# A change to a kernel

A Trainium2 kernel in Tile for eight cores. Each change is traced through the code before it is run; then its result is given, and at the end why.

## The inputs

From the reference program:

~~~python
kernel_name = 'mk_adj_preln_d1_adj_r2_91aaea'
~~~

The reference program's inputs, by name, type and shape, before any split over the cores:

~~~text
x: bfloat16 [32, 256, 128]
adj: bfloat16 [32, 256, 256]
L0_gnn_w_se: bfloat16 [3, 128]
L0_gnn_b_se: bfloat16 [3]
L0_gnn_conv1_w: bfloat16 [128, 128, 1]
L0_gnn_bn1_g: bfloat16 [128]
L0_gnn_bn1_b: bfloat16 [128]
L0_gnn_bn1_m: bfloat16 [128]
L0_gnn_bn1_v: bfloat16 [128]
L0_gnn_conv2_w: bfloat16 [128, 128, 17]
L0_gnn_bn2_g: bfloat16 [128]
L0_gnn_bn2_b: bfloat16 [128]
L0_gnn_bn2_m: bfloat16 [128]
L0_gnn_bn2_v: bfloat16 [128]
L0_gnn_w_msg: bfloat16 [128, 128]
L0_gnn_b_msg: bfloat16 [128]
L0_gnn_w_ih: bfloat16 [384, 256]
L0_gnn_b_ih: bfloat16 [384]
L0_gnn_w_hh: bfloat16 [384, 128]
L0_gnn_b_hh: bfloat16 [384]
~~~

## The kernel

This version passes the check below.

~~~python
from concourse import mybir
from concourse.libnrt import logical_to_physical_core_id, PhysicalAddress
from concourse.replica_groups import get_dma_mask_from_physical
N_CORES = 8
BF = mybir.dt.bfloat16
F32 = mybir.dt.float32
ACT = mybir.ActivationFunctionType
ALU = mybir.AluOpType
EPS = 1e-5
NG = 4
PADW = 272
TAPS = 17
ZW = 32
W8 = ("core_a", "core_b", "hbm")
def input_shard_spec():
    return {"x": (W8, None, None), "adj": (W8, None, None)}
def kernel(tc, ins, outs):
    nc = tc.nc
    out = outs[0]
    x, adj = ins["x"], ins["adj"]
    PE, A, V, G, S = nc.tensor, nc.scalar, nc.vector, nc.gpsimd, nc.sync
    def inp(name):
        return ins["L0_gnn_" + name]
    def col(ap, t=None):
        if t is None:
            return ap[:].rearrange("(p o) -> p o", o=1)
        return ap[:].rearrange("(t p) -> p t", p=128)
    with (
        tc.sbuf_pool(name="const", bufs=1) as const,
        tc.psum_pool(name="psum", bufs=8) as psum,
        tc.manual_schedule(),
    ):
        def sb(shape, name, dt=BF):
            return const.tile(shape, dt, name=name)
        def bank(shape, dt=F32):
            return psum.tile(shape, dt, name="bank", tag="bank")
        ident = sb([128, 128], "ident")
        e0 = sb([128, 128], "e0")
        warm = sb([128, 512], "warm")
        x_nat = sb([128, NG, 2, 128], "x_nat")
        adj_nat = sb([128, NG, 2, 256], "adj_nat")
        w2n = sb([128, 128, TAPS], "w2n")
        w2s = sb([128, 128, TAPS], "w2s")
        w2t = sb([128, TAPS, 128], "w2t")
        wc1 = sb([128, 128], "wc1")
        wmg = sb([128, 128], "wmg")
        wse = sb([3, 128], "wse")
        wc1t = sb([128, 128], "wc1t")
        wmgt = sb([128, 128], "wmgt")
        wset = sb([128, 2, 3], "wset")
        wih = sb([128, 3, 256], "wih")
        whh = sb([128, 3, 128], "whh")
        wiht = sb([128, 6, 128], "wiht")
        whht = sb([128, 3, 128], "whht")
        bn = [sb([128, 4], "bnp%d" % i) for i in range(2)]
        rsd = [sb([128, 1], "rsd%d" % i, F32) for i in range(2)]
        bsc = [sb([128, 1], "bsc%d" % i, F32) for i in range(2)]
        bsh = [sb([128, 1], "bsh%d" % i, F32) for i in range(2)]
        bih = sb([128, 3], "bih")
        bhh = sb([128, 3], "bhh")
        brz = sb([128, 2], "brz", F32)
        bhn = sb([128, 1], "bhn", F32)
        bnn = sb([128, 1], "bnn", F32)
        bms = sb([128, 131], "bms")
        junk = sb([1, 8], "junk", F32)
        eps = sb([128, 1], "eps", F32)
        h0 = sb([128, NG, PADW], "h0")
        h1 = sb([128, NG, PADW], "h1")
        hn = sb([128, NG, 2, 128], "hn")
        Z = sb([128, 2, (NG + 1) * ZW], "Z")
        sp = sb([128, 2, NG, 3], "sp", F32)
        sq = sb([128, 2, NG], "sq", F32)
        ab = sb([128, 2, 256], "ab")
        recv = sb([128, N_CORES, NG, 256], "recv")
        ob = sb([128, NG, 2, 128], "ob")
        def xh(g0):
            return x[g0:g0 + 2].rearrange("g (p c) d -> p g c d", c=2)
        def ah(g0):
            return adj[g0:g0 + 2].rearrange("g (p c) m -> p g c m", c=2)
        w2d = inp("conv2_w")
        S.dma_start(x_nat[:, 0:2], xh(0))
        A.dma_start(wc1[:], inp("conv1_w")[:].rearrange("o i k -> o (i k)"))
        S.dma_start(w2n[:, 0:64], w2d[:, 0:64])
        A.dma_start(bn[1][:, 0:1], col(inp("bn2_v")))
        S.dma_start(bn[1][:, 1:2], col(inp("bn2_g")))
        A.dma_start(w2n[:, 64:128], w2d[:, 64:128])
        S.dma_start(x_nat[:, 2:4], xh(2))
        S.dma_start(wmg[:], inp("w_msg")[:])
        S.dma_start(wse[:], inp("w_se")[:])
        S.dma_start(adj_nat[:, 0:2], ah(0))
        S.dma_start(adj_nat[:, 2:4], ah(2))
        S.dma_start(wih[:], inp("w_ih")[:].rearrange("(t p) i -> p t i", p=128))
        S.dma_start(whh[:], inp("w_hh")[:].rearrange("(t p) i -> p t i", p=128))
        V.memset(warm[:], 0.0)
        V.memset(junk[:], 0.0)
        V.memset(eps[:], EPS)
        V.memset(ident[:], 1.0)
        V.memset(e0[:], 0.0)
        V.memset(e0[0:1, :], 1.0)
        V.memset(bms[:], 0.0)
        for t in (h0, h1):
            V.memset(t[:, :, 0:8], 0.0)
            V.memset(t[:, :, 264:272], 0.0)
        V.memset(Z[:], 0.0)
        zv = Z[:].rearrange("p c (g k) -> p c g k", k=ZW)[:, :, 0:NG]
        V.memset(zv[:, :, :, 18:20], -1.0)
        A.activation(junk[:], junk[:], ACT.Sqrt)
        for k, nm in enumerate("vgmb"):
            G.dma_start(bn[0][:, k:k + 1], col(inp("bn1_" + nm)))
        G.affine_select(
            out=ident[:], in_=ident[:], pattern=[[-1, 128]], compare_op=ALU.is_equal,
            fill=0.0, base=0, channel_multiplier=1,
        )
        wps = bank([128, 512])
        for _ in range(15):
            PE.matmul(wps[:], warm[:, 0:128], warm[:], start=True, stop=True)
        def ln_stats(hf):
            st = sb([128, 4, 6], "st%d" % hf, F32)
            mv = sb([128, 4, 2], "mv%d" % hf, F32)
            xs = x_nat[:, 2 * hf:2 * hf + 2].rearrange("p g c d -> p (g c) d")
            for k in range(4):
                V.bn_stats(st[:, k], xs[:, k])
            for k in range(4):
                V.bn_aggr(mv[:, k], st[:, k])
            return mv
        def ln_rstd(hf, mv):
            rs = sb([128, 4], "rs%d" % hf, F32)
            sd = sb([128, 4], "sd%d" % hf, F32)
            A.activation(sd[:], mv[:, :, 1], ACT.Sqrt, bias=eps[:])
            V.reciprocal(rs[:], sd[:])
            return rs
        def ln_norm(hf, mv, rs, k):
            V.tensor_scalar(hn[:, 2 * hf + k // 2, k % 2], x_nat[:, 2 * hf + k // 2, k % 2],
                            mv[:, k, 0:1], rs[:, k:k + 1], ALU.subtract, ALU.mult)
        def bn_rstd(i):
            sd = sb([128, 1], "bsd%d" % i, F32)
            A.activation(sd[:], bn[i][:, 0:1], ACT.Sqrt, bias=eps[:])
            V.reciprocal(rsd[i][:], sd[:])
        def bn_scale(i):
            V.tensor_tensor(bsc[i][:], rsd[i][:], bn[i][:, 1:2], ALU.mult)
        def bn_shift(i):
            tmp = sb([128, 1], "bnt%d" % i, F32)
            V.tensor_tensor(tmp[:], bsc[i][:], bn[i][:, 2:3], ALU.mult)
            V.tensor_tensor(bsh[i][:], bn[i][:, 3:4], tmp[:], ALU.subtract)
        def h_tr(ps, g):
            for c in range(2):
                PE.transpose(ps[:, g % 2, c], hn[:, g, c], ident[:])
        def h_relu(ps, g):
            A.activation(h0[:, g, 8:264].rearrange("d (p c) -> d c p", c=2), ps[:, g % 2], ACT.Relu)
        mv0 = ln_stats(0)
        bn_rstd(1)
        rs0 = ln_rstd(0, mv0)
        G.dma_start(bms[0:1, 128:131], inp("b_se")[:].rearrange("(o d) -> o d", o=1))
        G.dma_start(bms[0:1, 0:128], inp("b_msg")[:].rearrange("(o d) -> o d", o=1))
        bn_scale(1)
        for k in range(4):
            ln_norm(0, mv0, rs0, k)
        V.tensor_scalar(w2s[:, 0:64], w2n[:, 0:64], bsc[1][:], None, ALU.mult)
        V.tensor_scalar(w2s[:, 64:128], w2n[:, 64:128], bsc[1][:], None, ALU.mult)
        wt = bank([128, 4, 128], BF)
        PE.transpose(wt[:, 0], wc1[:], ident[:])
        V.tensor_copy(wc1t[:], wt[:, 0])
        hps = bank([128, 2, 2, 128], BF)
        h_tr(hps, 0)
        h_relu(hps, 0)
        h_tr(hps, 1)
        h_relu(hps, 1)
        bn_rstd(0)
        for k, nm in ((2, "m"), (3, "b")):
            G.dma_start(bn[1][:, k:k + 1], col(inp("bn2_" + nm)))
        bn_scale(0)
        bn_shift(0)
        def conv1(hf):
            ps = bank([128, 2, 256])
            PE.matmul(ps[:], wc1t[:], h0[:, 2 * hf:2 * hf + 2, 8:264], start=True, stop=True)
            A.activation(h1[:, 2 * hf:2 * hf + 2, 8:264], ps[:], ACT.Relu, bias=bsh[0][:], scale=bsc[0][:])
        def w2_tr(k0, k1):
            ps = bank([128, 8, 128], BF)
            for k in range(k0, k1):
                PE.transpose(ps[:, k - k0], w2s[:, :, k], ident[:])
            return ps[:, 0:k1 - k0]
        pa = w2_tr(0, 6)
        V.tensor_copy(w2t[:, 0:6], pa)
        conv1(0)
        pb = w2_tr(6, 12)
        V.tensor_copy(w2t[:, 6:12], pb)
        pc = w2_tr(12, 17)
        A.copy(w2t[:, 12:17], pc)
        mv1 = ln_stats(1)
        rs1 = ln_rstd(1, mv1)
        A.activation(junk[:], junk[:], ACT.Tanh)
        G.dma_start(bih[:], col(inp("b_ih"), 3))
        G.dma_start(bhh[:], col(inp("b_hh"), 3))
        for k in range(4):
            ln_norm(1, mv1, rs1, k)
        PE.transpose(wt[:, 1], wmg[:], ident[:])
        PE.transpose(wt[:, 2, 0:4][:, 0:3], wse[:], ident[0:3, 0:3])
        A.copy(wmgt[:], wt[:, 1])
        for j in range(2):
            A.copy(wset[:, j], wt[:, 2, 0:3])
        def mask_tr(hf):
            mk = bank([128, 2, 2, 2, 128], BF)
            for g in range(2):
                a = adj_nat[:, 2 * hf + g].rearrange("p c (q k) -> p c k q", k=2)
                for mc in range(2):
                    for c in range(2):
                        PE.transpose(mk[:, g, mc, c], a[:, c, mc], ident[:])
            return mk
        def chunk(t, g, c, pad=8):
            return t[:, g, pad:pad + 256].rearrange("d (p c) -> d c p", c=2)[:, c]
        def conv2_mm(ps, gs, taps):
            for k in taps:
                if k < 0:
                    PE.matmul(ps, ident[:], h0[:, gs, 8:264], start=True, stop=False)
                else:
                    PE.matmul(ps, w2t[:, k], h1[:, gs, k:k + 256], start=False, stop=k == TAPS - 1)
        mk = [None, None]
        msg = [sb([128, 2, 2, 128], "msg%d" % i) for i in range(2)]
        def msg_mm(hf):
            ps = bank([128, 2, 2, 128])
            for g in range(2):
                for c in range(2):
                    PE.matmul(ps[:, g, c], chunk(h0, 2 * hf + g, c), wmgt[:], start=g + c == 0, stop=False)
            PE.matmul(ps[:].rearrange("p g c d -> p (g c) d"), e0[:],
                      bms[:, 0:128].unsqueeze(1).to_broadcast([128, 4, 128]), start=False, stop=True)
            A.activation(msg[hf][:], ps[:], ACT.Relu)
        c2a = bank([128, 2, 256])
        conv2_mm(c2a[:], slice(0, 2), range(-1, 7))
        mk[0] = mask_tr(0)
        hps = bank([128, 2, 2, 128], BF)
        h_tr(hps, 2)
        h_relu(hps, 2)
        h_tr(hps, 3)
        h_relu(hps, 3)
        conv2_mm(c2a[:], slice(0, 2), range(7, 14))
        conv1(1)
        sps = bank([128, 2, NG, 2, 3])
        for c in range(2):
            for g in range(NG):
                PE.matmul(sps[:, c, g], chunk(h0, g, c), wset[:], start=g + c == 0, stop=False)
        PE.matmul(sps[:].rearrange("p c g s r -> p (c g s) r"), e0[:],
                  bms[:, 128:131].unsqueeze(1).to_broadcast([128, 16, 3]), start=False, stop=True)
        conv2_mm(c2a[:], slice(0, 2), range(14, 17))
        s6 = sps[:].rearrange("p c g s r -> p c g (s r)")
        V.tensor_copy(zv[:, :, :, 3:9], s6)
        A.activation(sp[:], s6[:, :, :, 0:3], ACT.Square, scale=0.5 ** 0.5)
        V.tensor_tensor(zv[:, :, :, 0:3], s6[:, :, :, 0:3], zv[:, :, :, 3:6], ALU.subtract)
        V.tensor_reduce(sq[:], sp[:], mybir.AxisListType.X, ALU.add)
        V.tensor_tensor(zv[:, :, :, 9:12], s6[:, :, :, 0:3], zv[:, :, :, 3:6], ALU.subtract)
        V.tensor_copy(zv[:, :, :, 15], sq[:])
        V.tensor_copy(zv[:, :, :, 21], sq[:])
        V.tensor_tensor(zv[:, :, :, 16], sq[:], zv[:, :, :, 15], ALU.subtract)
        V.tensor_tensor(zv[:, :, :, 22], sq[:], zv[:, :, :, 15], ALU.subtract)
        bn_shift(1)
        xc = sb([128, NG, 256], "xc")
        A.activation(xc[:, 0:2], c2a[:], ACT.Relu, bias=bsh[1][:])
        msg_mm(0)
        mk[1] = mask_tr(1)
        zp = bank([128, 2, 2, 128], BF)
        for w in range(2):
            for c in range(2):
                PE.transpose(zp[:, w, c], Z[:, c, 3 * w:3 * w + 128], ident[:])
        V.tensor_copy(ab[:], zp[:].rearrange("k w c p -> k w (c p)"))
        msg_mm(1)
        G.tensor_scalar(whh[:, 2], whh[:, 2], 0.5, None, ALU.mult)
        G.tensor_tensor(brz[:], bih[:, 0:2], bhh[:, 0:2], ALU.add)
        G.tensor_scalar(brz[:], brz[:], 0.5, None, ALU.mult)
        G.tensor_scalar(bhn[:], bhh[:, 2:3], 0.5, None, ALU.mult)
        G.tensor_tensor(bnn[:], bih[:, 2:3], bhn[:], ALU.add)
        ps = bank([128, 8, 128], BF)
        for t in range(3):
            for b in range(2):
                PE.transpose(ps[:, 2 * t + b], wih[:, t, b * 128:b * 128 + 128], ident[:])
        V.tensor_copy(wiht[:], ps[:, 0:6])
        ps = bank([128, 8, 128], BF)
        for t in range(3):
            PE.transpose(ps[:, t], whh[:, t], ident[:])
        V.tensor_copy(whht[:], ps[:, 0:3])
        ex = sb([128, NG, 2, 256], "ex")
        am = sb([128, NG, 2, 256], "am")
        xn = sb([128, NG, 256], "xn")
        def dist(g):
            ps = bank([128, 2, 256])
            r = slice(32 * g, 32 * g + 32)
            for mc in range(2):
                PE.matmul(ps[:, mc], ab[r, 0, mc * 128:mc * 128 + 128], ab[r, 1],
                          start=True, stop=True)
            A.activation(ex[:, g], ps[:], ACT.Exp, scale=2.0)
            V.tensor_tensor(am[:, g], ex[:, g], mk[g // 2][:, g % 2].rearrange("m a c p -> m a (c p)"), ALU.mult)
        def nmp(hf):
            ps = bank([128, 2, 256])
            for g in range(2):
                for mc in range(2):
                    PE.matmul(ps[:, g], msg[hf][:, g, mc], am[:, 2 * hf + g, mc],
                              start=mc == 0, stop=mc == 1)
            V.tensor_copy(xn[:, 2 * hf:2 * hf + 2].rearrange("d g (p c) -> d g c p", c=2),
                          ps[:].rearrange("d g (c p) -> d g c p", c=2))
        def gru_pre(gs):
            n = gs.stop - gs.start
            hh = h0[:, gs, 8:264]
            p = [bank([128, n, 256]) for _ in range(4)]
            PE.matmul(p[3][:], whht[:, 2], hh, start=True, stop=True)
            for t in range(2):
                PE.matmul(p[t][:], whht[:, t], hh, start=True, stop=False)
                PE.matmul(p[t][:], wiht[:, 2 * t + 1], xn[:, gs], start=False, stop=False)
            PE.matmul(p[2][:], whht[:, 2], hh, start=True, stop=False)
            PE.matmul(p[2][:], wiht[:, 5], xn[:, gs], start=False, stop=False)
            return p
        def gru_main(gs, p, nm):
            n = gs.stop - gs.start
            hh = h0[:, gs, 8:264]
            rp, zp, np_, p2 = p
            def t_(name):
                return sb([128, n, 256], name + nm)
            PE.matmul(rp[:], wiht[:, 0], xc[:, gs], start=False, stop=True)
            tr = t_("tr")
            A.activation(tr[:], rp[:], ACT.Tanh, bias=brz[:, 0:1], scale=0.5)
            PE.matmul(np_[:], wiht[:, 4], xc[:, gs], start=False, stop=False)
            PE.matmul(zp[:], wiht[:, 2], xc[:, gs], start=False, stop=True)
            q = t_("q")
            V.scalar_tensor_tensor(q[:], p2[:], bhn[:], tr[:], ALU.add, ALU.mult)
            tz = t_("tz")
            A.activation(tz[:], zp[:], ACT.Tanh, bias=brz[:, 1:2], scale=0.5)
            return rp, tz, np_, q
        def gru_mid(gs, np_, q, nm):
            n = gs.stop - gs.start
            PE.matmul(np_[:], ident[:], q[:], start=False, stop=True)
            nn = sb([128, n, 256], "nn" + nm)
            A.activation(nn[:], np_[:], ACT.Tanh, bias=bnn[:])
            return nn
        def gru_post(gs, tz, nn, nm):
            n = gs.stop - gs.start
            hh = h0[:, gs, 8:264]
            zc = sb([128, n, 256], "zc" + nm)
            V.tensor_scalar(zc[:], tz[:], 0.5, 0.5, ALU.mult, ALU.add)
            d = sb([128, n, 256], "d" + nm)
            V.tensor_tensor(d[:], hh, nn[:], ALU.subtract)
            e = sb([128, n, 256], "e" + nm)
            V.tensor_tensor(e[:], zc[:], d[:], ALU.mult)
            f = sb([128, n, 256], "f" + nm)
            V.tensor_tensor(f[:], nn[:], e[:], ALU.add)
            return f
        def gru_out(gs, f):
            n = gs.stop - gs.start
            po = bank([128, n, 2, 128], BF)
            for g in range(n):
                for c in range(2):
                    PE.transpose(po[:, g, c], chunk(f, g, c, 0), ident[:])
            V.tensor_tensor(ob[:, gs], po[:], x_nat[:, gs], ALU.add)
        P0, P2, P3 = slice(0, 2), slice(2, 3), slice(3, 4)
        for g in range(2):
            dist(g)
        c2b = bank([128, 1, 256])
        conv2_mm(c2b[:], P2, range(-1, 9))
        nmp(0)
        conv2_mm(c2b[:], P2, range(9, 17))
        A.activation(xc[:, P2], c2b[:], ACT.Relu, bias=bsh[1][:])
        with tc.collective(replica_groups=[list(range(N_CORES))], shared_outs=[recv[:]], sems=3) as cc:
            def exchange(i, gs):
                n = gs.stop - gs.start
                for arm in tc.SwitchCoreId([mybir.EngineType.Pool, mybir.EngineType.SP]):
                    rank = arm.logical % N_CORES
                    base = arm.logical - rank
                    def phys(r):
                        return logical_to_physical_core_id(base + r, arm.node_id_4)
                    def mask(r):
                        return get_dma_mask_from_physical(phys(r), phys(0))
                    rv = recv[:].rearrange("p r g k -> p g r k")
                    if rank:
                        to = PhysicalAddress.from_phys(phys(0), node_id=arm.node_id_4)
                        assert to.rid == arm.pa.rid
                        cc.remote_dma(
                            recv[:, rank, gs], ob[:, gs].rearrange("p g c d -> p g (c d)"),
                            remote_sem=cc.sems[i],
                            pid=to.pnc, routing_id=to.rid, dma_engine_mask=mask(rank),
                        )
                    else:
                        total = sum(bin(mask(r)).count("1") for r in range(1, N_CORES))
                        o = out[:].rearrange("(r g) (p c) d -> g p r (c d)", g=NG, c=2)
                        for g in range(gs.start, gs.stop):
                            nc.sync.dma_start(o[g][:, 0], ob[:, g].rearrange("p c d -> p (c d)"))
                        cc.wait_entry_barrier(synchronizes=[recv[:, :, gs]])
                        cc.wait_inc(cc.sems[i], total, acquire=[recv[:, :, gs]])
                        for g in range(gs.start, gs.stop):
                            nc.sync.dma_start(o[g][:, 1:], recv[:, 1:, g])
            p = gru_pre(P0)
            _, tz, np_, q = gru_main(P0, p, "a")
            for g in range(2, 4):
                dist(g)
            nn = gru_mid(P0, np_, q, "a")
            f = gru_post(P0, tz, nn, "a")
            c2c = bank([128, 1, 256])
            conv2_mm(c2c[:], P3, range(-1, 8))
            gru_out(P0, f)
            nmp(1)
            exchange(0, P0)
            p = gru_pre(P2)
            _, tz, np_, q = gru_main(P2, p, "b")
            conv2_mm(c2c[:], P3, range(8, 14))
            nn = gru_mid(P2, np_, q, "b")
            f = gru_post(P2, tz, nn, "b")
            conv2_mm(c2c[:], P3, range(14, 17))
            A.activation(xc[:, P3], c2c[:], ACT.Relu, bias=bsh[1][:])
            gru_out(P2, f)
            exchange(1, P2)
            p = gru_pre(P3)
            _, tz, np_, q = gru_main(P3, p, "c")
            nn = gru_mid(P3, np_, q, "c")
            f = gru_post(P3, tz, nn, "c")
            gru_out(P3, f)
            exchange(2, P3)
~~~

## The check

Each version is built for the chip and then run in the instruction-level simulator with its race detector on. The run must end, and the outputs must be finite and agree with the reference within bounds. A version can fail by a data race, a semaphore race, a deadlock, NaN or inf, wrong values, a read of memory that it has not written, or a refusal by the build. The simulator fills memory that was never written with NaN and refuses most reads of bytes that still belong to an earlier tile. Tile gives a tile its slot at its first write; tiles of one tag take their slots in the order in which the code first writes them, while other ready work may be reordered; a deadlock over slots is found when the kernel is built. The race detector takes semaphore waits and drains, with what follows from them, as order. Queue order serves between TensorE's matmuls and transposes, except in the row-tile case below; on another engine it does not order a compute instruction's write after an earlier compute instruction's read, whatever the distance. It also counts as data races, when nothing orders them, two engines on one PSUM bank and 32-partition quadrant, reads included; two matmuls from different row tiles of one tiling mode into one bank and quadrant; and two Pool instructions in which different Q7 cores both read or both write the same 16 partitions, the cores being counted from each operand's start partition. A wait on an engine's compute instruction covers its earlier compute instructions. Most reads of SBUF or PSUM bytes last written under another tensor's name are refused, padding included.

## Change 1, to the kernel above

~~~diff
--- before.py
+++ after.py
@@ -36,11 +36,10 @@
             return psum.tile(shape, dt, name="bank", tag="bank")
         ident = sb([128, 128], "ident")
         e0 = sb([128, 128], "e0")
-        warm = sb([128, 512], "warm")
+        warm = sb([128, 128], "warm")
         x_nat = sb([128, NG, 2, 128], "x_nat")
         adj_nat = sb([128, NG, 2, 256], "adj_nat")
         w2n = sb([128, 128, TAPS], "w2n")
-        w2s = sb([128, 128, TAPS], "w2s")
         w2t = sb([128, TAPS, 128], "w2t")
         wc1 = sb([128, 128], "wc1")
         wmg = sb([128, 128], "wmg")
@@ -77,13 +76,11 @@
             return x[g0:g0 + 2].rearrange("g (p c) d -> p g c d", c=2)
         def ah(g0):
             return adj[g0:g0 + 2].rearrange("g (p c) m -> p g c m", c=2)
-        w2d = inp("conv2_w")
         S.dma_start(x_nat[:, 0:2], xh(0))
-        A.dma_start(wc1[:], inp("conv1_w")[:].rearrange("o i k -> o (i k)"))
-        S.dma_start(w2n[:, 0:64], w2d[:, 0:64])
-        A.dma_start(bn[1][:, 0:1], col(inp("bn2_v")))
-        S.dma_start(bn[1][:, 1:2], col(inp("bn2_g")))
-        A.dma_start(w2n[:, 64:128], w2d[:, 64:128])
+        V.memset(junk[:], 0.0)
+        A.activation(junk[:], junk[:], ACT.Sqrt)
+        A.dma_start(w2n[:], inp("conv2_w")[:])
+        S.dma_start(wc1[:], inp("conv1_w")[:].rearrange("o i k -> o (i k)"))
         S.dma_start(x_nat[:, 2:4], xh(2))
         S.dma_start(wmg[:], inp("w_msg")[:])
         S.dma_start(wse[:], inp("w_se")[:])
@@ -92,7 +89,6 @@
         S.dma_start(wih[:], inp("w_ih")[:].rearrange("(t p) i -> p t i", p=128))
         S.dma_start(whh[:], inp("w_hh")[:].rearrange("(t p) i -> p t i", p=128))
         V.memset(warm[:], 0.0)
-        V.memset(junk[:], 0.0)
         V.memset(eps[:], EPS)
         V.memset(ident[:], 1.0)
         V.memset(e0[:], 0.0)
@@ -101,120 +97,126 @@
         for t in (h0, h1):
             V.memset(t[:, :, 0:8], 0.0)
             V.memset(t[:, :, 264:272], 0.0)
+        zv = Z[:].rearrange("p c (g k) -> p c g k", k=ZW)[:, :, 0:NG]
         V.memset(Z[:], 0.0)
-        zv = Z[:].rearrange("p c (g k) -> p c g k", k=ZW)[:, :, 0:NG]
         V.memset(zv[:, :, :, 18:20], -1.0)
-        A.activation(junk[:], junk[:], ACT.Sqrt)
         for k, nm in enumerate("vgmb"):
             G.dma_start(bn[0][:, k:k + 1], col(inp("bn1_" + nm)))
         G.affine_select(
             out=ident[:], in_=ident[:], pattern=[[-1, 128]], compare_op=ALU.is_equal,
             fill=0.0, base=0, channel_multiplier=1,
         )
+        G.dma_start(bms[0:1, 128:131], inp("b_se")[:].rearrange("(o d) -> o d", o=1))
+        G.dma_start(bms[0:1, 0:128], inp("b_msg")[:].rearrange("(o d) -> o d", o=1))
+        for k, nm in enumerate("vgmb"):
+            G.dma_start(bn[1][:, k:k + 1], col(inp("bn2_" + nm)))
+        G.dma_start(bih[:], col(inp("b_ih"), 3))
+        G.dma_start(bhh[:], col(inp("b_hh"), 3))
         wps = bank([128, 512])
-        for _ in range(15):
-            PE.matmul(wps[:], warm[:, 0:128], warm[:], start=True, stop=True)
+        wr = warm[:].unsqueeze(1).to_broadcast([128, 4, 128])
+        for _ in range(9):
+            PE.matmul(wps[:].rearrange("p (a b) -> p a b", a=4), warm[:], wr, start=True, stop=True)
+        st = [sb([128, 4, 6], "st%d" % i, F32) for i in range(2)]
+        mv = [sb([128, 4, 2], "mv%d" % i, F32) for i in range(2)]
+        sd = [sb([128, 4], "sd%d" % i, F32) for i in range(2)]
+        rs = [sb([128, 4], "rs%d" % i, F32) for i in range(2)]
         def ln_stats(hf):
-            st = sb([128, 4, 6], "st%d" % hf, F32)
-            mv = sb([128, 4, 2], "mv%d" % hf, F32)
             xs = x_nat[:, 2 * hf:2 * hf + 2].rearrange("p g c d -> p (g c) d")
             for k in range(4):
-                V.bn_stats(st[:, k], xs[:, k])
+                V.bn_stats(st[hf][:, k], xs[:, k])
             for k in range(4):
-                V.bn_aggr(mv[:, k], st[:, k])
-            return mv
-        def ln_rstd(hf, mv):
-            rs = sb([128, 4], "rs%d" % hf, F32)
-            sd = sb([128, 4], "sd%d" % hf, F32)
-            A.activation(sd[:], mv[:, :, 1], ACT.Sqrt, bias=eps[:])
-            V.reciprocal(rs[:], sd[:])
-            return rs
-        def ln_norm(hf, mv, rs, k):
-            V.tensor_scalar(hn[:, 2 * hf + k // 2, k % 2], x_nat[:, 2 * hf + k // 2, k % 2],
-                            mv[:, k, 0:1], rs[:, k:k + 1], ALU.subtract, ALU.mult)
-        def bn_rstd(i):
-            sd = sb([128, 1], "bsd%d" % i, F32)
-            A.activation(sd[:], bn[i][:, 0:1], ACT.Sqrt, bias=eps[:])
-            V.reciprocal(rsd[i][:], sd[:])
+                V.bn_aggr(mv[hf][:, k], st[hf][:, k])
+        def ln_rstd(hf):
+            A.activation(sd[hf][:], mv[hf][:, :, 1], ACT.Sqrt, bias=eps[:])
+            V.reciprocal(rs[hf][:], sd[hf][:])
+        def ln_norm(g):
+            hf, k = g // 2, 2 * (g % 2)
+            for c in range(2):
+                V.tensor_scalar(hn[:, g, c], x_nat[:, g, c], mv[hf][:, k + c, 0:1],
+                                rs[hf][:, k + c:k + c + 1], ALU.subtract, ALU.mult)
+        bsd = [sb([128, 1], "bsd%d" % i, F32) for i in range(2)]
+        def bn_sqrt(i):
+            A.activation(bsd[i][:], bn[i][:, 0:1], ACT.Sqrt, bias=eps[:])
         def bn_scale(i):
+            V.reciprocal(rsd[i][:], bsd[i][:])
             V.tensor_tensor(bsc[i][:], rsd[i][:], bn[i][:, 1:2], ALU.mult)
         def bn_shift(i):
             tmp = sb([128, 1], "bnt%d" % i, F32)
             V.tensor_tensor(tmp[:], bsc[i][:], bn[i][:, 2:3], ALU.mult)
             V.tensor_tensor(bsh[i][:], bn[i][:, 3:4], tmp[:], ALU.subtract)
-        def h_tr(ps, g):
+        hps = [None] * NG
+        def h_tr(g):
+            if g % 2 == 0:
+                hps[g] = hps[g + 1] = bank([128, 2, 2, 128], BF)
             for c in range(2):
-                PE.transpose(ps[:, g % 2, c], hn[:, g, c], ident[:])
-        def h_relu(ps, g):
-            A.activation(h0[:, g, 8:264].rearrange("d (p c) -> d c p", c=2), ps[:, g % 2], ACT.Relu)
-        mv0 = ln_stats(0)
-        bn_rstd(1)
-        rs0 = ln_rstd(0, mv0)
-        G.dma_start(bms[0:1, 128:131], inp("b_se")[:].rearrange("(o d) -> o d", o=1))
-        G.dma_start(bms[0:1, 0:128], inp("b_msg")[:].rearrange("(o d) -> o d", o=1))
-        bn_scale(1)
-        for k in range(4):
-            ln_norm(0, mv0, rs0, k)
-        V.tensor_scalar(w2s[:, 0:64], w2n[:, 0:64], bsc[1][:], None, ALU.mult)
-        V.tensor_scalar(w2s[:, 64:128], w2n[:, 64:128], bsc[1][:], None, ALU.mult)
+                PE.transpose(hps[g][:, g % 2, c], hn[:, g, c], ident[:])
+        def h_relu(g):
+            A.activation(h0[:, g, 8:264].rearrange("d (p c) -> d c p", c=2), hps[g][:, g % 2], ACT.Relu)
+        def conv1(g):
+            ps = bank([128, 256])
+            PE.matmul(ps[:], wc1t[:], h0[:, g, 8:264], start=True, stop=True)
+            A.activation(h1[:, g, 8:264], ps[:], ACT.Relu, bias=bsh[0][:], scale=bsc[0][:])
+        def w2_tr(k0, k1):
+            ps = bank([128, 8, 128], BF)
+            for k in range(k0, k1):
+                PE.transpose(ps[:, k - k0], w2n[:, :, k], ident[:])
+            return ps[:, 0:k1 - k0]
+        ln_stats(0)
+        ln_rstd(0)
+        ln_norm(0)
+        ln_norm(1)
+        bn_sqrt(0)
+        bn_scale(0)
         wt = bank([128, 4, 128], BF)
         PE.transpose(wt[:, 0], wc1[:], ident[:])
         V.tensor_copy(wc1t[:], wt[:, 0])
-        hps = bank([128, 2, 2, 128], BF)
-        h_tr(hps, 0)
-        h_relu(hps, 0)
-        h_tr(hps, 1)
-        h_relu(hps, 1)
-        bn_rstd(0)
-        for k, nm in ((2, "m"), (3, "b")):
-            G.dma_start(bn[1][:, k:k + 1], col(inp("bn2_" + nm)))
-        bn_scale(0)
         bn_shift(0)
-        def conv1(hf):
-            ps = bank([128, 2, 256])
-            PE.matmul(ps[:], wc1t[:], h0[:, 2 * hf:2 * hf + 2, 8:264], start=True, stop=True)
-            A.activation(h1[:, 2 * hf:2 * hf + 2, 8:264], ps[:], ACT.Relu, bias=bsh[0][:], scale=bsc[0][:])
-        def w2_tr(k0, k1):
-            ps = bank([128, 8, 128], BF)
-            for k in range(k0, k1):
-                PE.transpose(ps[:, k - k0], w2s[:, :, k], ident[:])
-            return ps[:, 0:k1 - k0]
+        h_tr(0)
+        h_relu(0)
         pa = w2_tr(0, 6)
         V.tensor_copy(w2t[:, 0:6], pa)
+        h_tr(1)
+        h_relu(1)
         conv1(0)
         pb = w2_tr(6, 12)
         V.tensor_copy(w2t[:, 6:12], pb)
+        conv1(1)
         pc = w2_tr(12, 17)
         A.copy(w2t[:, 12:17], pc)
-        mv1 = ln_stats(1)
-        rs1 = ln_rstd(1, mv1)
-        A.activation(junk[:], junk[:], ACT.Tanh)
-        G.dma_start(bih[:], col(inp("b_ih"), 3))
-        G.dma_start(bhh[:], col(inp("b_hh"), 3))
-        for k in range(4):
-            ln_norm(1, mv1, rs1, k)
         PE.transpose(wt[:, 1], wmg[:], ident[:])
         PE.transpose(wt[:, 2, 0:4][:, 0:3], wse[:], ident[0:3, 0:3])
         A.copy(wmgt[:], wt[:, 1])
         for j in range(2):
             A.copy(wset[:, j], wt[:, 2, 0:3])
-        def mask_tr(hf):
-            mk = bank([128, 2, 2, 2, 128], BF)
-            for g in range(2):
-                a = adj_nat[:, 2 * hf + g].rearrange("p c (q k) -> p c k q", k=2)
-                for mc in range(2):
-                    for c in range(2):
-                        PE.transpose(mk[:, g, mc, c], a[:, c, mc], ident[:])
-            return mk
+        bn_sqrt(1)
+        ln_stats(1)
+        ln_rstd(1)
+        A.activation(junk[:], junk[:], ACT.Tanh)
+        bn_scale(1)
+        ln_norm(2)
+        ln_norm(3)
+        bn_shift(1)
+        mk = [None] * NG
+        def mask_tr(g):
+            if g % 2 == 0:
+                mk[g] = mk[g + 1] = bank([128, 2, 2, 2, 128], BF)
+            a = adj_nat[:, g].rearrange("p c (q k) -> p c k q", k=2)
+            for mc in range(2):
+                for c in range(2):
+                    PE.transpose(mk[g][:, g % 2, mc, c], a[:, c, mc], ident[:])
         def chunk(t, g, c, pad=8):
             return t[:, g, pad:pad + 256].rearrange("d (p c) -> d c p", c=2)[:, c]
-        def conv2_mm(ps, gs, taps):
-            for k in taps:
-                if k < 0:
-                    PE.matmul(ps, ident[:], h0[:, gs, 8:264], start=True, stop=False)
-                else:
-                    PE.matmul(ps, w2t[:, k], h1[:, gs, k:k + 256], start=False, stop=k == TAPS - 1)
-        mk = [None, None]
+        c2 = [None] * NG
+        def conv2(g, k0, k1):
+            if k0 == 0:
+                c2[g] = bank([128, 256])
+            for k in range(k0, k1):
+                PE.matmul(c2[g][:], w2t[:, k], h1[:, g, k:k + 256], start=k == 0, stop=k == TAPS - 1)
+        xt = sb([128, NG, 256], "xt")
+        xc = sb([128, NG, 256], "xc")
+        def conv2_out(g):
+            V.scalar_tensor_tensor(xt[:, g], c2[g][:], bsc[1][:], h0[:, g, 8:264], ALU.mult, ALU.add)
+            V.tensor_scalar(xc[:, g], xt[:, g], bsh[1][:], 0.0, ALU.add, ALU.max)
         msg = [sb([128, 2, 2, 128], "msg%d" % i) for i in range(2)]
         def msg_mm(hf):
             ps = bank([128, 2, 2, 128])
@@ -224,49 +226,50 @@
             PE.matmul(ps[:].rearrange("p g c d -> p (g c) d"), e0[:],
                       bms[:, 0:128].unsqueeze(1).to_broadcast([128, 4, 128]), start=False, stop=True)
             A.activation(msg[hf][:], ps[:], ACT.Relu)
-        c2a = bank([128, 2, 256])
-        conv2_mm(c2a[:], slice(0, 2), range(-1, 7))
-        mk[0] = mask_tr(0)
-        hps = bank([128, 2, 2, 128], BF)
-        h_tr(hps, 2)
-        h_relu(hps, 2)
-        h_tr(hps, 3)
-        h_relu(hps, 3)
-        conv2_mm(c2a[:], slice(0, 2), range(7, 14))
-        conv1(1)
+        conv2(0, 0, 17)
+        h_tr(2)
+        h_relu(2)
+        mask_tr(0)
+        h_tr(3)
+        h_relu(3)
+        conv2_out(0)
+        mask_tr(1)
+        conv2(1, 0, 6)
+        conv1(2)
+        conv1(3)
+        conv2(1, 6, 10)
         sps = bank([128, 2, NG, 2, 3])
         for c in range(2):
             for g in range(NG):
                 PE.matmul(sps[:, c, g], chunk(h0, g, c), wset[:], start=g + c == 0, stop=False)
         PE.matmul(sps[:].rearrange("p c g s r -> p (c g s) r"), e0[:],
                   bms[:, 128:131].unsqueeze(1).to_broadcast([128, 16, 3]), start=False, stop=True)
-        conv2_mm(c2a[:], slice(0, 2), range(14, 17))
+        conv2(1, 10, 17)
         s6 = sps[:].rearrange("p c g s r -> p c g (s r)")
         V.tensor_copy(zv[:, :, :, 3:9], s6)
         A.activation(sp[:], s6[:, :, :, 0:3], ACT.Square, scale=0.5 ** 0.5)
         V.tensor_tensor(zv[:, :, :, 0:3], s6[:, :, :, 0:3], zv[:, :, :, 3:6], ALU.subtract)
+        V.tensor_tensor(zv[:, :, :, 9:12], s6[:, :, :, 0:3], zv[:, :, :, 3:6], ALU.subtract)
         V.tensor_reduce(sq[:], sp[:], mybir.AxisListType.X, ALU.add)
-        V.tensor_tensor(zv[:, :, :, 9:12], s6[:, :, :, 0:3], zv[:, :, :, 3:6], ALU.subtract)
         V.tensor_copy(zv[:, :, :, 15], sq[:])
         V.tensor_copy(zv[:, :, :, 21], sq[:])
         V.tensor_tensor(zv[:, :, :, 16], sq[:], zv[:, :, :, 15], ALU.subtract)
         V.tensor_tensor(zv[:, :, :, 22], sq[:], zv[:, :, :, 15], ALU.subtract)
-        bn_shift(1)
-        xc = sb([128, NG, 256], "xc")
-        A.activation(xc[:, 0:2], c2a[:], ACT.Relu, bias=bsh[1][:])
+        conv2_out(1)
         msg_mm(0)
-        mk[1] = mask_tr(1)
+        mask_tr(2)
         zp = bank([128, 2, 2, 128], BF)
         for w in range(2):
             for c in range(2):
                 PE.transpose(zp[:, w, c], Z[:, c, 3 * w:3 * w + 128], ident[:])
         V.tensor_copy(ab[:], zp[:].rearrange("k w c p -> k w (c p)"))
+        mask_tr(3)
         msg_mm(1)
         G.tensor_scalar(whh[:, 2], whh[:, 2], 0.5, None, ALU.mult)
         G.tensor_tensor(brz[:], bih[:, 0:2], bhh[:, 0:2], ALU.add)
         G.tensor_scalar(brz[:], brz[:], 0.5, None, ALU.mult)
         G.tensor_scalar(bhn[:], bhh[:, 2:3], 0.5, None, ALU.mult)
-        G.tensor_tensor(bnn[:], bih[:, 2:3], bhn[:], ALU.add)
+        G.tensor_copy(bnn[:], bih[:, 2:3])
         ps = bank([128, 8, 128], BF)
         for t in range(3):
             for b in range(2):
@@ -286,78 +289,83 @@
                 PE.matmul(ps[:, mc], ab[r, 0, mc * 128:mc * 128 + 128], ab[r, 1],
                           start=True, stop=True)
             A.activation(ex[:, g], ps[:], ACT.Exp, scale=2.0)
-            V.tensor_tensor(am[:, g], ex[:, g], mk[g // 2][:, g % 2].rearrange("m a c p -> m a (c p)"), ALU.mult)
-        def nmp(hf):
-            ps = bank([128, 2, 256])
-            for g in range(2):
-                for mc in range(2):
-                    PE.matmul(ps[:, g], msg[hf][:, g, mc], am[:, 2 * hf + g, mc],
-                              start=mc == 0, stop=mc == 1)
-            V.tensor_copy(xn[:, 2 * hf:2 * hf + 2].rearrange("d g (p c) -> d g c p", c=2),
-                          ps[:].rearrange("d g (c p) -> d g c p", c=2))
-        def gru_pre(gs):
-            n = gs.stop - gs.start
-            hh = h0[:, gs, 8:264]
-            p = [bank([128, n, 256]) for _ in range(4)]
-            PE.matmul(p[3][:], whht[:, 2], hh, start=True, stop=True)
-            for t in range(2):
-                PE.matmul(p[t][:], whht[:, t], hh, start=True, stop=False)
-                PE.matmul(p[t][:], wiht[:, 2 * t + 1], xn[:, gs], start=False, stop=False)
-            PE.matmul(p[2][:], whht[:, 2], hh, start=True, stop=False)
-            PE.matmul(p[2][:], wiht[:, 5], xn[:, gs], start=False, stop=False)
-            return p
-        def gru_main(gs, p, nm):
-            n = gs.stop - gs.start
-            hh = h0[:, gs, 8:264]
-            rp, zp, np_, p2 = p
-            def t_(name):
-                return sb([128, n, 256], name + nm)
-            PE.matmul(rp[:], wiht[:, 0], xc[:, gs], start=False, stop=True)
-            tr = t_("tr")
-            A.activation(tr[:], rp[:], ACT.Tanh, bias=brz[:, 0:1], scale=0.5)
-            PE.matmul(np_[:], wiht[:, 4], xc[:, gs], start=False, stop=False)
-            PE.matmul(zp[:], wiht[:, 2], xc[:, gs], start=False, stop=True)
-            q = t_("q")
-            V.scalar_tensor_tensor(q[:], p2[:], bhn[:], tr[:], ALU.add, ALU.mult)
-            tz = t_("tz")
-            A.activation(tz[:], zp[:], ACT.Tanh, bias=brz[:, 1:2], scale=0.5)
-            return rp, tz, np_, q
-        def gru_mid(gs, np_, q, nm):
-            n = gs.stop - gs.start
-            PE.matmul(np_[:], ident[:], q[:], start=False, stop=True)
-            nn = sb([128, n, 256], "nn" + nm)
-            A.activation(nn[:], np_[:], ACT.Tanh, bias=bnn[:])
-            return nn
-        def gru_post(gs, tz, nn, nm):
-            n = gs.stop - gs.start
-            hh = h0[:, gs, 8:264]
-            zc = sb([128, n, 256], "zc" + nm)
-            V.tensor_scalar(zc[:], tz[:], 0.5, 0.5, ALU.mult, ALU.add)
-            d = sb([128, n, 256], "d" + nm)
-            V.tensor_tensor(d[:], hh, nn[:], ALU.subtract)
-            e = sb([128, n, 256], "e" + nm)
-            V.tensor_tensor(e[:], zc[:], d[:], ALU.mult)
-            f = sb([128, n, 256], "f" + nm)
-            V.tensor_tensor(f[:], nn[:], e[:], ALU.add)
-            return f
-        def gru_out(gs, f):
-            n = gs.stop - gs.start
-            po = bank([128, n, 2, 128], BF)
-            for g in range(n):
-                for c in range(2):
-                    PE.transpose(po[:, g, c], chunk(f, g, c, 0), ident[:])
-            V.tensor_tensor(ob[:, gs], po[:], x_nat[:, gs], ALU.add)
-        P0, P2, P3 = slice(0, 2), slice(2, 3), slice(3, 4)
-        for g in range(2):
+            V.tensor_tensor(am[:, g], ex[:, g], mk[g][:, g % 2].rearrange("m a c p -> m a (c p)"), ALU.mult)
+        def nmp(g):
+            ps = bank([128, 256])
+            for mc in range(2):
+                PE.matmul(ps[:], msg[g // 2][:, g % 2, mc], am[:, g, mc], start=mc == 0, stop=mc == 1)
+            A.copy(xn[:, g].rearrange("d (p c) -> d c p", c=2), ps[:].rearrange("d (c p) -> d c p", c=2))
+        class Gru:
+            def __init__(self, gs, nm):
+                self.gs, self.nm, self.n = gs, nm, gs.stop - gs.start
+                self.hh = h0[:, gs, 8:264]
+            def t(self, name):
+                return sb([128, self.n, 256], name + self.nm)
+            def hidden(self):
+                ps = bank([128, self.n, 256])
+                PE.matmul(ps[:], whht[:, 2], self.hh, start=True, stop=True)
+                self.gh = self.t("gh")
+                A.activation(self.gh[:], ps[:], ACT.Identity, bias=bhn[:])
+            def pre(self, gates):
+                self.p = getattr(self, "p", {})
+                for t in gates:
+                    ps = self.p[t] = bank([128, self.n, 256])
+                    if t < 2:
+                        PE.matmul(ps[:], whht[:, t], self.hh, start=True, stop=False)
+                    PE.matmul(ps[:], wiht[:, 2 * t + 1], xn[:, self.gs], start=t == 2, stop=False)
+            def main(self, add_on_pe):
+                p = self.p
+                self.pe = add_on_pe
+                PE.matmul(p[0][:], wiht[:, 0], xc[:, self.gs], start=False, stop=True)
+                tr = self.t("tr")
+                A.activation(tr[:], p[0][:], ACT.Tanh, bias=brz[:, 0:1], scale=0.5)
+                PE.matmul(p[2][:], wiht[:, 4], xc[:, self.gs], start=False, stop=not add_on_pe)
+                PE.matmul(p[1][:], wiht[:, 2], xc[:, self.gs], start=False, stop=True)
+                self.q = self.t("q")
+                V.scalar_tensor_tensor(self.q[:], tr[:], 1.0, self.gh[:], ALU.add, ALU.mult)
+                self.tz = self.t("tz")
+                A.activation(self.tz[:], p[1][:], ACT.Tanh, bias=brz[:, 1:2], scale=0.5)
+            def mid(self):
+                if self.pe:
+                    PE.matmul(self.p[2][:], ident[:], self.q[:], start=False, stop=True)
+                    arg = self.p[2]
+                else:
+                    arg = self.t("a")
+                    V.tensor_tensor(arg[:], self.p[2][:], self.q[:], ALU.add)
+                self.nn = self.t("nn")
+                A.activation(self.nn[:], arg[:], ACT.Tanh, bias=bnn[:])
+            def post(self):
+                zc, d, e, f = (self.t(k) for k in ("zc", "d", "e", "f"))
+                V.tensor_scalar(zc[:], self.tz[:], 0.5, 0.5, ALU.mult, ALU.add)
+                V.tensor_tensor(d[:], self.hh, self.nn[:], ALU.subtract)
+                V.tensor_tensor(e[:], zc[:], d[:], ALU.mult)
+                V.tensor_tensor(f[:], self.nn[:], e[:], ALU.add)
+                self.f = f
+            def out(self):
+                po = bank([128, self.n, 2, 128], BF)
+                for g in range(self.n):
+                    for c in range(2):
+                        PE.transpose(po[:, g, c], chunk(self.f, g, c, 0), ident[:])
+                V.tensor_tensor(ob[:, self.gs], po[:], x_nat[:, self.gs], ALU.add)
+        for g in range(4):
             dist(g)
-        c2b = bank([128, 1, 256])
-        conv2_mm(c2b[:], P2, range(-1, 9))
+        conv2(2, 0, 10)
         nmp(0)
-        conv2_mm(c2b[:], P2, range(9, 17))
-        A.activation(xc[:, P2], c2b[:], ACT.Relu, bias=bsh[1][:])
-        with tc.collective(replica_groups=[list(range(N_CORES))], shared_outs=[recv[:]], sems=3) as cc:
+        nmp(1)
+        conv2(2, 10, 17)
+        conv2_out(2)
+        nmp(2)
+        nmp(3)
+        P = [slice(0, 2), slice(2, 3), slice(3, 4)]
+        ga, gb, gc = (Gru(P[i], "abc"[i]) for i in range(3))
+        ga.hidden()
+        ga.pre((0, 2, 1))
+        ga.main(False)
+        with tc.collective(replica_groups=[list(range(N_CORES))], shared_outs=[recv[:]], sems=5) as cc:
+            sems = list(cc.sems)
             def exchange(i, gs):
-                n = gs.stop - gs.start
+                groups = [(1, 8)] if i < 2 else [(1, 4), (4, 6), (6, 8)]
+                ss = [sems.pop(0) for _ in groups]
                 for arm in tc.SwitchCoreId([mybir.EngineType.Pool, mybir.EngineType.SP]):
                     rank = arm.logical % N_CORES
                     base = arm.logical - rank
@@ -365,47 +373,44 @@
                         return logical_to_physical_core_id(base + r, arm.node_id_4)
                     def mask(r):
                         return get_dma_mask_from_physical(phys(r), phys(0))
-                    rv = recv[:].rearrange("p r g k -> p g r k")
                     if rank:
                         to = PhysicalAddress.from_phys(phys(0), node_id=arm.node_id_4)
                         assert to.rid == arm.pa.rid
+                        sem = next(s for s, (a, b) in zip(ss, groups) if a <= rank < b)
                         cc.remote_dma(
                             recv[:, rank, gs], ob[:, gs].rearrange("p g c d -> p g (c d)"),
-                            remote_sem=cc.sems[i],
+                            remote_sem=sem,
                             pid=to.pnc, routing_id=to.rid, dma_engine_mask=mask(rank),
                         )
                     else:
-                        total = sum(bin(mask(r)).count("1") for r in range(1, N_CORES))
                         o = out[:].rearrange("(r g) (p c) d -> g p r (c d)", g=NG, c=2)
                         for g in range(gs.start, gs.stop):
                             nc.sync.dma_start(o[g][:, 0], ob[:, g].rearrange("p c d -> p (c d)"))
                         cc.wait_entry_barrier(synchronizes=[recv[:, :, gs]])
-                        cc.wait_inc(cc.sems[i], total, acquire=[recv[:, :, gs]])
-                        for g in range(gs.start, gs.stop):
-                            nc.sync.dma_start(o[g][:, 1:], recv[:, 1:, g])
-            p = gru_pre(P0)
-            _, tz, np_, q = gru_main(P0, p, "a")
-            for g in range(2, 4):
-                dist(g)
-            nn = gru_mid(P0, np_, q, "a")
-            f = gru_post(P0, tz, nn, "a")
-            c2c = bank([128, 1, 256])
-            conv2_mm(c2c[:], P3, range(-1, 8))
-            gru_out(P0, f)
-            nmp(1)
-            exchange(0, P0)
-            p = gru_pre(P2)
-            _, tz, np_, q = gru_main(P2, p, "b")
-            conv2_mm(c2c[:], P3, range(8, 14))
-            nn = gru_mid(P2, np_, q, "b")
-            f = gru_post(P2, tz, nn, "b")
-            conv2_mm(c2c[:], P3, range(14, 17))
-            A.activation(xc[:, P3], c2c[:], ACT.Relu, bias=bsh[1][:])
-            gru_out(P2, f)
-            exchange(1, P2)
-            p = gru_pre(P3)
-            _, tz, np_, q = gru_main(P3, p, "c")
-            nn = gru_mid(P3, np_, q, "c")
-            f = gru_post(P3, tz, nn, "c")
-            gru_out(P3, f)
-            exchange(2, P3)
+                        for s, (a, b) in zip(ss, groups):
+                            total = sum(bin(mask(r)).count("1") for r in range(a, b))
+                            cc.wait_inc(s, total, acquire=[recv[:, a:b, gs]])
+                        for a, b in groups:
+                            for g in range(gs.start, gs.stop):
+                                nc.sync.dma_start(o[g][:, a:b], recv[:, a:b, g])
+            conv2(3, 0, 9)
+            ga.mid()
+            gb.hidden()
+            gb.pre((0, 2, 1))
+            gb.main(True)
+            ga.post()
+            conv2(3, 9, 17)
+            gb.mid()
+            ga.out()
+            exchange(0, P[0])
+            conv2_out(3)
+            gc.hidden()
+            gc.pre((0, 2, 1))
+            gb.post()
+            gc.main(True)
+            gb.out()
+            exchange(1, P[1])
+            gc.mid()
+            gc.post()
+            gc.out()
+            exchange(2, P[2])
~~~

### Trace

1. The diff, hunk by hunk.
- `warm` shrinks to [128,128]; `w2s` goes.
- Loads: `w2n` arrives in one A DMA, `wc1` moves to S, and all `bn[1]` columns, `bms`, `bih` and `bhh` load on G. The `junk` memset and Sqrt move up.
- Warm-up: 9 matmuls with a broadcast `wr`.
- `ln_norm` becomes per graph; tiles `st`, `mv`, `sd`, `rs`, `bsd` are made early.
- `conv1`, `conv2`, `mask_tr` and `nmp` go per graph. BN2 scale, residual and shift move to `conv2_out` through new `xt`.
- `bnn` becomes a copy of `bih[:, 2:3]`.
- The GRU becomes class `Gru`, with a new `gh` and a two-way `mid`.
- The collective takes 5 semaphores; the last exchange uses three sender groups. The tail is reordered.

2. Warm-up. `wr = warm[:].unsqueeze(1).to_broadcast([128, 4, 128])` streams 4·128 = 512 columns into `wps` viewed as [128,4,128], 512 fp32 = 2 KiB, one bank. `V.memset(warm[:], 0.0)` precedes it. `junk` is zeroed on V before `A.activation(junk[:], junk[:], ACT.Sqrt)`. Both closed by those memsets.

3. Are the moved G loads overwritten by a later memset? `V.memset(bms[:], 0.0)` stands before both `bms` DMAs, so row 0 receives its biases last. `bn[1]` columns 0..3 are all written by `for k, nm in enumerate("vgmb")` before `bn_sqrt(1)` reads column 0. `ident` is memset and then masked before the first transpose. `zv = Z[:]...` now precedes the memset, but it is only a view; the first access is still the memset.

4. LN indices. For g=0, hf=0, k=0 reads mv rows 0,1; for g=1, k=2 gives rows 2,3; for g=3, hf=1, rows 2,3. `xs` flattens "(g c)", so row 2·(g%2)+c is right.

5. Is BN2 still right without `w2s`? Formerly output channel o, the partition of `w2n`, was scaled by `bsc[1]`, and after the transpose it is the output partition of conv2. Now `V.scalar_tensor_tensor(xt[:, g], c2[g][:], bsc[1][:], h0[:, g, 8:264], ALU.mult, ALU.add)` gives conv·bsc + h0, and the next line adds `bsh[1]` and clamps at 0. The same value, with one extra bf16 rounding. Operands: one PSUM tensor, one SBUF tensor; the Trainium skill's PSUM page allows at most one PSUM tensor input on VectorE. `bn_scale(1)` and `bn_shift(1)` come before `conv2_out(0)` on V. `start=k == 0` opens each group: k=0 starts, 1..15 add, 16 stops; for graph 1 the splits are 0-6, 6-10, 10-17, without gap.

6. GRU algebra. `whh[:, 2]` and `bhn` are halved. Old argument: h/2 + Wi·x + (h/2+bhn)·tr + bih + bhn, where h is the unhalved hidden product. New: `gh` = h/2+bhn, q = (tr+1)·gh, plus Wi·x and `bnn` = bih. Equal. Gate 2 must then open its own group: `start=t == 2` on the `wiht[:, 5]` matmul does it, while gates 0 and 1 open on `whht`. In `main`, gate 2 adds `wiht[:, 4]`. For "a", `mid` adds PSUM `p[2]` and SBUF `q` on V; for "b" and "c" the identity matmul stops the group.

7. Do tile names collide in the pool with bufs=1? `t("a")` occurs only for instance "a", giving "aa". Instance "b" would have given "ab", the name of an existing tile, but `gb.main(True)` takes the other arm. "da","ea","fa","qa","gha" and the rest are new. No collision.

8. Do the 8 PSUM slots deadlock? First writes in order: wps, wt, hps01, pa, conv1(0), pb, conv1(1), pc, c2[0], hps23, mk01, c2[1], conv1(2), conv1(3), sps, msg0, mk23, zp, msg1, two weight banks, four dist, c2[2], nmp0, nmp1, nmp2, nmp3, ga.hidden, three ga gates, c2[3], gb.hidden, three gb gates. Long holders up to dist are mk01, mk23 and, for a time, c2[1]; wt ends with the `wset` copies. With slots taken from the free pool, five or more remain for banks whose readers follow directly. At gb.pre: ga gates 0,1,2 + c2[3] + gb.hidden + three = 8 even if nothing were freed, and the readers of ga's gates stand before. At gc.pre: c2[3], po, gc.hidden, three gates, and possibly gb's gate 2: 7. No cycle.

9. Would a strict rotation block? The earlier order had mk0 as the 9th tile and the first weight bank as the 17th, before `dist(0)` reads mk0; that build succeeds, so rotation is not the rule.

10. Engine order around the tail. V: q of a, argument of a, q of b, post a, `ob` of a, `conv2_out(3)`, post b, q of c, `ob` of b. PE: conv2(3) first part, gb gates, rest of conv2(3), `gb.mid`, transposes of a. q of b precedes `ga.post` on V, so `gb.mid` is fed. A gives `gh` of c before tanh of c. No engine waits on its own later work.

11. Bank and row-tile conflicts. `dist(g)` multiplies rows 32g..32g+31, each into its own bank; reuse follows the Exp that reads it. `h_tr(1)` writes the bank A reads in `h_relu(0)`; Tile's per-bank dependency orders them. `sps` starts once at g+c=0, then relies on cleared bits; conv2(1) between uses another bank. The two starts in `dist` precede no later accumulation.

12. Pool: `G.tensor_copy(bnn[:], bih[:, 2:3])` is SBUF only and starts at partition 0. `nmp` now copies PSUM on A, permitted; both views are [128,2,128].

13. Exchange. Semaphores popped: 1 + 1 + 3 = 5 = `sems=5`. Rank 3 takes group (1,4), rank 4 (4,6), rank 7 (6,8). Rank 0 waits on each with `total` over `range(a, b)`, matching exactly its senders, and acquires `recv[:, a:b, gs]`. Output DMAs follow all waits and cover ranks 1..7 once. Can one semaphore meet two streams? No: each is popped once, and each wait demands every increment.

14. SBUF: minus 4352 and 768 bytes, plus `xt` 2048, `gh` 2048, "aa" 1024, with the old gate-time tiles unchanged; no growth of note.

15. Weighing: no fault found. The riskiest new access is the split wait before reading `recv[:, a:b, g]`, closed by `cc.wait_inc(s, total, acquire=[recv[:, a:b, gs]])` for every group beforehand. The residual risk is the extra bf16 rounding and the builder's view of several waits. A pass is forecast.

Verdict before the run: it passes the check (chance of passing: 82 in 100).

### Result

The version passed the check.

## Why change 1 passed

A near version read memory that it had not written, or went out of bounds:

~~~text
concourse.bass_interp.WorkerFailure: Worker process crashed during simulation: 1 (exit code 1), 2 (exit code 1), 3 (exit code 1), 4 (exit code 1), 5 (exit code 1), 6 (exit code 1), 7 (exit code 1), 8 (exit code 1)
Worker 1 raised RuntimeError: Attempt to read data for sbuf tensor junk_133 (id: 37) accessed memory that's uninitialized
(The other workers' errors are in this exception's `raised`, and on stderr.)
~~~

From that version to this one:

~~~diff
--- before.py
+++ after.py
@@ -78,4 +78,5 @@
             return adj[g0:g0 + 2].rearrange("g (p c) m -> p g c m", c=2)
         S.dma_start(x_nat[:, 0:2], xh(0))
+        V.memset(junk[:], 0.0)
         A.activation(junk[:], junk[:], ACT.Sqrt)
         A.dma_start(w2n[:], inp("conv2_w")[:])
@@ -100,5 +101,4 @@
         V.memset(Z[:], 0.0)
         V.memset(zv[:, :, :, 18:20], -1.0)
-        G.memset(junk[:], 0.0)
         for k, nm in enumerate("vgmb"):
             G.dma_start(bn[0][:, k:k + 1], col(inp("bn1_" + nm)))
~~~

The easiest place to break is the table warm-up. `A.activation(junk[:], junk[:], ACT.Sqrt)` moves to the third statement of the load block, and it reads `junk` as well as writing it. Its bytes must be written by an earlier statement. `V.memset(junk[:], 0.0)`, moved up to stand just above it, does that. Tile takes the dependency in code order and makes the ACT read wait for the Vector write.

The near version's memset was on Pool, `G.memset(junk[:], 0.0)`, placed after the activation in the code. There the memset could only be ordered after the read, so the first access to `junk` was a read. The message names that tile: "sbuf tensor junk_133 ... accessed memory that's uninitialized". The deciding difference is the order of the two statements; a Pool memset placed before the activation was not run. The rule, most reads of never-written bytes are refused, comes from the check and the message. The kernel before the change was protected by the same Vector memset standing before its activation.

The other moves also hold in the code. `bms` is zeroed before its DMAs, gate 2 opens with `start=t == 2`, and five semaphores are each taken once. `junk` feeds only `junk`, so the near fault would not alter an output; that was not run on a chip.

The trace in hindsight. The forecast was right. Step 2 decided it: it placed the `junk` memset on V ahead of the Sqrt, which is exactly what the near version lacked.

Step 13 is false in "Rank 0 waits on each" and "Output DMAs follow all waits". `cc.wait_inc` executes nothing here; it declares the count, and each later DMA that reads `recv[:, a:b, g]` waits for the count on its own slice. The conclusion stands, since each slice is acquired before its DMA is written.

Four smaller slips change no conclusion. Step 5's "one extra bf16 rounding" counts the rounding into `xt` but not the rounding into the bf16 tile `w2s`, which the change removes. Step 7 calls "da", "ea", "fa" and "qa" new, but the kernel before the change made tiles of those names too. Step 8's sum of 8 at `gb.pre` does not hold "even if nothing were freed": it leaves out the bank of `ga.hidden`, which is free because the activation into `gh` reads it earlier. In step 11 no conv2(1) matmul stands between those of `sps`; the `sps` matmuls stand between two parts of conv2(1).

The recounts agree: 4352 + 768 = 5120 bytes removed, 2048 + 2048 + 1024 = 5120 added; `sems=5` matches 1 + 1 + 3. Step 9's reading of slot allocation is an inference from the earlier build. The pass settles step 15's doubts about rounding and the several waits.

To carry over. When an in-place warm-up activation is moved earlier, check that the memset of its scratch tile still stands before it in the code, because Tile orders accesses by code order and cannot supply a write that comes later.
